# A change to a kernel

A Trainium2 kernel in Tile. Each change is traced through the code before it is run; then its result is given, and at the end why.

## The inputs

From the reference program:

~~~python
kernel_name = 'mk_seq_preln_d1_jaxref_r4_bfeaa9'
_drawn_inputs = setup_inputs
def setup_inputs(seed: int=0):
    np.random.seed(seed)
    _w = jnp.asarray
    def _L0_attn_setup():
        import jax, jax.numpy as jnp
        import numpy as np
        from jax import lax
        DIM = 256
        B, N = (4, 1024)
        def _rmsnorm(x, gamma):
            scale = jnp.asarray(x.shape[-1], x.dtype) ** 0.5
            norm = jnp.sqrt(jnp.sum(x * x, axis=-1, keepdims=True))
            return x / jnp.maximum(norm, 1e-12) * scale * gamma
        key = jax.random.key(seed)
        k1, k2 = jax.random.split(key)
        x = jax.random.normal(k1, (B, N, DIM), dtype=jnp.float32)
        w_qkva = jax.random.normal(k2, (3 * DIM, DIM), dtype=jnp.float32) * DIM ** (-0.5)
        gamma = jnp.ones((DIM,), dtype=jnp.float32)
        return {'x': x, 'w_qkva': w_qkva, 'gamma': gamma}
    _L0_attn_in = _L0_attn_setup()
    def _L0_ffn_setup():
        import jax, jax.numpy as jnp
        import numpy as np
        D_MODEL = 256
        HIDDEN = 1024
        NUM_ROUTED = 7
        TOP_K = 2
        def _swiglu(x_flat, wg, wu, wd):
            g = jnp.einsum('nd,edh->enh', x_flat, wg)
            u = jnp.einsum('nd,edh->enh', x_flat, wu)
            h = jax.nn.silu(g) * u
            return jnp.einsum('enh,ehd->end', h, wd)
        key = jax.random.key(seed)
        ks = jax.random.split(key, 8)
        s = 0.02
        return {'x': jax.random.normal(ks[0], (4, 512, D_MODEL), jnp.float32), 'router_w': jax.random.normal(ks[1], (NUM_ROUTED, D_MODEL), jnp.float32) * s, 'w_gate': jax.random.normal(ks[2], (NUM_ROUTED, D_MODEL, HIDDEN), jnp.float32) * s, 'w_up': jax.random.normal(ks[3], (NUM_ROUTED, D_MODEL, HIDDEN), jnp.float32) * s, 'w_down': jax.random.normal(ks[4], (NUM_ROUTED, HIDDEN, D_MODEL), jnp.float32) * s, 'sw_gate': jax.random.normal(ks[5], (1, D_MODEL, HIDDEN), jnp.float32) * s, 'sw_up': jax.random.normal(ks[6], (1, D_MODEL, HIDDEN), jnp.float32) * s, 'sw_down': jax.random.normal(ks[7], (1, HIDDEN, D_MODEL), jnp.float32) * s}
    _L0_ffn_in = _L0_ffn_setup()
    _d = {'L0_attn_x': _L0_attn_in['x'], 'L0_attn_w_qkva': _L0_attn_in['w_qkva'], 'L0_attn_gamma': _L0_attn_in['gamma'], 'L0_ffn_router_w': _L0_ffn_in['router_w'], 'L0_ffn_w_gate': _L0_ffn_in['w_gate'], 'L0_ffn_w_up': _L0_ffn_in['w_up'], 'L0_ffn_w_down': _L0_ffn_in['w_down'], 'L0_ffn_sw_gate': _L0_ffn_in['sw_gate'], 'L0_ffn_sw_up': _L0_ffn_in['sw_up'], 'L0_ffn_sw_down': _L0_ffn_in['sw_down']}
    _x0 = _d['L0_attn_x']
    _d['L0_attn_x'] = jax.random.normal(jax.random.fold_in(jax.random.key(seed), 1), (4, 1024, 256), dtype=_x0.dtype)
    del _x0
    return _d
def setup_inputs(seed=0):
    import zlib
    import numpy as np
    out = dict(_drawn_inputs(seed))
    spreads = {'L0_attn_gamma': (1.0, 0.2)}
    factors = {'L0_ffn_router_w': 4.691,
     'L0_ffn_w_gate': 3.991,
     'L0_ffn_w_up': 3.944,
     'L0_ffn_w_down': 3.948,
     'L0_ffn_sw_gate': 2.85,
     'L0_ffn_sw_up': 2.817,
     'L0_ffn_sw_down': 2.818}
    for name, (base, spread) in spreads.items():
        noise = np.random.default_rng([zlib.crc32(name.encode()), seed]).standard_normal(out[name].shape)
        drawn = base * np.exp(spread * noise) if base else spread * noise
        out[name] = jnp.asarray(drawn.astype(out[name].dtype))
    for name, factor in factors.items():
        out[name] = (out[name] * factor).astype(out[name].dtype)
    return out
~~~

## The kernel

This version passes the check below.

~~~python
from collections import deque
from contextlib import ExitStack
import concourse.bass as bass
import concourse.tile as tile
from concourse import mybir
from concourse.bass import ts
from concourse.masks import make_identity, make_upper_triangular
from concourse._compat import with_exitstack
FP = mybir.dt.float32
AF = mybir.ActivationFunctionType
ALU = mybir.AluOpType
AX = mybir.AxisListType
P = 128
LN_EPS = 1e-5
NORM2_MIN = 1e-24
@with_exitstack
def kernel_body(
    ctx: ExitStack,
    tc: tile.TileContext,
    x: bass.AP,
    w_qkva: bass.AP,
    gamma: bass.AP,
    router_w: bass.AP,
    w_gate: bass.AP,
    w_up: bass.AP,
    w_down: bass.AP,
    sw_gate: bass.AP,
    sw_up: bass.AP,
    sw_down: bass.AP,
    out: bass.AP,
):
    nc = tc.nc
    B, S, D = x.shape
    E, _, F = w_gate.shape
    ND = D // P
    NF = F // P
    NO = w_qkva.shape[0] // P
    TB = 512
    NT = TB // P
    BPB = S // TB
    NBLK = B * BPB
    NTILE = NBLK * NT
    EARLY = 5
    LAG = 4
    LA, NA = 512, 14
    LB, NB = 256, 5
    LC, NC = 128, 6
    NS = 1
    SLOTS = NA * LA + NB * LB + NC * LC
    NU = 2 * B * S // LC // 2
    places = [(b, j) for j in range(BPB) for b in range(B)]
    x_t = x.rearrange("b (j t p) d -> b j p t d", p=P, t=NT)
    out_t = out.rearrange("b (j t p) d -> b j p t d", p=P, t=NT)
    const = ctx.enter_context(tc.tile_pool(name="const", bufs=1))
    res = ctx.enter_context(tc.tile_pool(name="res", bufs=1))
    work = ctx.enter_context(tc.tile_pool(name="work", bufs=2))
    small = ctx.enter_context(tc.tile_pool(name="small", bufs=2))
    hp = ctx.enter_context(tc.tile_pool(name="hp", bufs=16))
    blk = ctx.enter_context(tc.tile_pool(name="blk", bufs=12))
    wp = ctx.enter_context(tc.tile_pool(name="wp", bufs=2))
    sp = ctx.enter_context(tc.tile_pool(name="sp", bufs=NF // 2))
    ps_mm = ctx.enter_context(tc.tile_pool(name="ps_mm", bufs=6, space=bass.MemoryType.PSUM))
    ps_o = ctx.enter_context(tc.tile_pool(name="ps_o", bufs=2, space=bass.MemoryType.PSUM))
    ordered = {mybir.EngineType.PE, mybir.EngineType.DVE, mybir.EngineType.Activation, mybir.EngineType.SP}
    ctx.enter_context(tc.manual_schedule(engines=ordered))
    xs = tc.dram_tile([SLOTS, D], FP, name="xs")
    ys = tc.dram_tile([SLOTS, D], FP, name="ys")
    FH = F // 2
    NP = NF // 2
    sums_of = tc.dram_tile([(E + 1) * NP, P, 4 * 2 * P], FP, name="sums_of")
    acc = [res.tile([P, NT, D], FP, tag=f"acc{s}", name=f"acc{s}") for s in range(NBLK)]
    xnT = [None] * NBLK
    full = [P, NTILE, E]
    oh = [res.tile(full, FP, tag=f"oh{k}", name=f"oh{k}") for k in range(2)]
    wt = [res.tile([P, NTILE], FP, tag=f"wt{k}", name=f"wt{k}") for k in range(2)]
    lg = res.tile(full, FP, tag="lg", name="lg")
    pre = res.tile(full, FP, tag="pre", name="pre")
    tot = res.tile([P, E, NTILE], FP, tag="tot", name="tot")
    mv2 = res.tile([P, NTILE, 2], FP, tag="mv2", name="mv2")
    roots = res.tile([P, NBLK + 2, 2 * NT], FP, tag="roots", name="roots")
    rstd = {}
    def load_x(s):
        b, j = places[s]
        nc.sync.dma_start(out=acc[s], in_=x_t[b, j])
    for t in range(NT):
        queue = nc.sync if t % 2 == 0 else nc.scalar
        queue.dma_start(out=acc[0][:, t, :], in_=x_t[0, 0][:, t, :])
    gam = const.tile([ND, P], FP, tag="gam", name="gam")
    nc.scalar.dma_start(out=gam, in_=gamma.rearrange("(c p) -> c p", p=P))
    wq = [blk.tile([P, NO // 2, D], FP, tag="blk", name=f"wq{k}") for k in range(2)]
    for k in range(2):
        nc.sync.dma_start(
            out=wq[k], in_=w_qkva.rearrange("(k o p) d -> k p o d", k=2, p=P)[k]
        )
    rw = work.tile([E, D], FP, tag="row", name="rw", bufs=8)
    nc.scalar.dma_start(out=rw, in_=router_w)
    for s in range(1, 4):
        load_x(s)
    def two_matrices(name, gate, up):
        t = wp.tile([P, 2, ND, F], FP, tag="wgu", name=f"wgu{name}")
        for k, w in enumerate((gate, up)):
            nc.sync.dma_start(out=t[:, k], in_=w.rearrange("(c p) f -> p c f", p=P))
        return t
    def third_matrix(name, down):
        t = wp.tile([P, NF, D], FP, tag="wd", name=f"wd{name}")
        nc.sync.dma_start(out=t, in_=down.rearrange("(c p) f -> p c f", p=P))
        return t
    shared = [two_matrices("_s", sw_gate[0], sw_up[0]), third_matrix("_s", sw_down[0])]
    for s in range(4, NBLK):
        load_x(s)
    ident = const.tile([P, P], FP, tag="ident", name="ident")
    make_identity(nc, ident)
    zero = const.tile([P, 1, D], FP, tag="zero", name="zero")
    nc.gpsimd.memset(zero, 0.0)
    zeros = nc.sync.dma_start(
        out=xs.rearrange("(p r) d -> p r d", p=P), in_=zero.to_broadcast([P, SLOTS // P, D])
    )
    nc.sync.dma_start(
        out=ys[SLOTS - (NC - NS) * LC :, :].rearrange("(p r) d -> p r d", p=P),
        in_=zero.to_broadcast([P, NC - NS, D]),
    )
    below = const.tile([P, P], FP, tag="below", name="below")
    make_upper_triangular(nc, below, val=1.0, diag=False)
    ones = const.tile([P, P], FP, tag="ones", name="ones")
    nc.gpsimd.memset(ones, 1.0)
    prio = const.tile([P, E], FP, tag="prio", name="prio")
    for e in range(E):
        nc.gpsimd.memset(prio[:, e : e + 1], float(E - e))
    step_i = const.tile([P, NU], mybir.dt.int32, tag="step_i", name="step_i")
    nc.gpsimd.iota(step_i, pattern=[[1, NU]], base=0, channel_multiplier=0)
    step = const.tile([P, NU], FP, tag="step", name="step")
    nc.gpsimd.tensor_copy(step, step_i)
    going = const.tile([P, E, NTILE], FP, tag="going", name="going")
    nc.gpsimd.memset(going, 1.0)
    nc.gpsimd.memset(going[:, :, 0:1], 0.0)
    def stats(s, mv, which):
        for t in range(NT):
            st = small.tile([P, 6], FP, tag="st", name=f"st{which}_{s}_{t}", bufs=4)
            nc.vector.bn_stats(st, acc[s][:, t, :])
            nc.vector.bn_aggr(mv[:, t, :], st)
    def normalized(s, t, mv, scale, which):
        xn = work.tile([P, D], FP, tag="row", name=f"xn{which}_{s}_{t}", bufs=8)
        nc.vector.tensor_scalar(
            xn, acc[s][:, t, :], mv[:, t, 0:1], scale[:, t : t + 1], ALU.subtract, ALU.mult
        )
        return xn
    def transposed(xn, s, which):
        dst = blk.tile([P, ND, TB], FP, tag="blk", name=f"T{which}_{s}")
        pts = [ps_mm.tile([P, TB], FP, tag="mm", name=f"pt{which}_{s}_{c}") for c in range(ND)]
        for t in range(NT):
            for c in range(ND):
                nc.tensor.transpose(pts[c][:, ts(t, P)], xn[t][:, ts(c, P)], ident)
        for c in range(ND):
            nc.scalar.copy(dst[:, c, :], pts[c])
        return dst
    xn1, hT, xn2, made, last = {}, {}, {}, {}, {}
    mv1 = {}
    def stats1(s):
        mv1[s] = small.tile([P, NT, 2], FP, tag="mv1", name=f"mv1_{s}", bufs=3)
        stats(s, mv1[s], 1)
    def norm(two, one):
        n = max(one - 2, 0) if one is not None else two
        root = roots[:, n if two is not None else NBLK + one]
        if two is not None:
            nc.vector.tensor_scalar_add(root[:, :NT], mv2[:, ts(two, NT), 1], LN_EPS)
        if one is not None:
            v = mv1[one][:, :, 1]
            nc.vector.tensor_scalar(root[:, NT:], v, LN_EPS, NORM2_MIN / D, ALU.add, ALU.mult)
            nc.vector.tensor_tensor(root[:, NT:], root[:, NT:], v, ALU.max)
        at = slice(0 if two is not None else NT, 2 * NT if one is not None else NT)
        nc.vector.reciprocal(root[:, at], root[:, at])
        nc.scalar.activation(root[:, at], root[:, at], AF.Sqrt)
        if two is not None:
            rstd[two] = root[:, :NT]
            mv = mv2[:, ts(two, NT), :]
            xn2[two] = [normalized(two, t, mv, rstd[two], 2) for t in range(NT)]
        if one is not None:
            xn1[one] = [normalized(one, t, mv1[one], root[:, NT:], 1) for t in range(NT)]
    def turn1(s):
        hT[s] = transposed(xn1.pop(s), s, 1)
    def qkva(s, c):
        b, j = places[s]
        ps = {}
        for k, part in ((2, "a"), (1, "kv"), (0, "q")):
            ps[part] = ps_mm.tile([P, TB], FP, tag="mm", name=f"{part}_{s}_{c}")
            for kc in range(ND):
                nc.tensor.matmul(
                    ps[part],
                    lhsT=wqT[:, kc, ts(k * ND + c, P)],
                    rhs=hT[s][:, kc, :],
                    start=(kc == 0),
                    stop=(kc == ND - 1),
                )
        a = hp.tile([P, TB], FP, tag="h", name=f"a_{s}_{c}")
        nc.scalar.activation(a, ps["a"], AF.Sigmoid)
        y = hp.tile([P, TB], FP, tag="h", name=f"y_{s}_{c}")
        nc.vector.tensor_tensor_scan(
            y, a, ps["kv"], 0.0 if j == 0 else last[b, c], ALU.mult, ALU.add
        )
        qy = hp.tile([P, TB], FP, tag="h", name=f"qy_{s}_{c}")
        nc.vector.tensor_mul(qy, ps["q"], y)
        if j + 1 < BPB:
            last[b, c] = const.tile([P, 1], FP, tag=f"last{b}_{c}", name=f"last{b}_{c}")
            nc.vector.tensor_copy(last[b, c], y[:, TB - 1 : TB])
        made[s, c] = qy
    def residual(s, c):
        qy = made.pop((s, c))
        pt = ps_o.tile([P, NT, P], FP, tag="o", name=f"pt_y{s}_{c}")
        for t in range(NT):
            nc.tensor.transpose(pt[:, t, :], qy[:, ts(t, P)], ident)
        nc.vector.tensor_add(acc[s][:, :, ts(c, P)], pt, acc[s][:, :, ts(c, P)])
    def stats2(s):
        stats(s, mv2[:, ts(s, NT), :], 2)
    def turn2(s):
        xnT[s] = transposed(xn2.pop(s), s, 2)
    def logits(s):
        pl = ps_o.tile([P, NT, E], FP, tag="o", name=f"pl_{s}")
        for t in range(NT):
            for c in range(ND):
                nc.tensor.matmul(
                    pl[:, t, :],
                    lhsT=xnT[s][:, c, ts(t, P)],
                    rhs=rwT[:, c, :],
                    start=(c == 0),
                    stop=(c == ND - 1),
                )
        nc.vector.tensor_copy(lg[:, ts(s, NT), :], pl)
    def weight_sums(e):
        w = shared[0] if e == E else two_matrices(f"_sum{e}", w_gate[e], w_up[e])
        kept = []
        for p in range(NP):
            t = sp.tile([P, 4, 2, P], FP, tag="s", name=f"s_sum{e}_{p}")
            lo, hi = ts(p, P), slice(FH + p * P, FH + (p + 1) * P)
            a11, a12 = w[:, :, 0, lo], w[:, :, 1, lo]
            a21, a22 = w[:, :, 0, hi], w[:, :, 1, hi]
            s1, s2, s3, s4 = (t[:, k] for k in range(4))
            nc.gpsimd.tensor_tensor(s1, a21, a22, ALU.add)
            nc.gpsimd.tensor_tensor(s3, a11, a21, ALU.subtract)
            nc.gpsimd.tensor_tensor(s2, s1, a11, ALU.subtract)
            nc.gpsimd.tensor_tensor(s4, a12, s2, ALU.subtract)
            nc.sync.dma_start(
                out=sums_of[e * NP + p], in_=t.rearrange("p k m f -> p (k m f)")
            )
            kept.append(t)
        return kept
    def route(g, first, n):
        at = slice(first, first + n)
        part = [P, n, E]
        prio_b = prio.unsqueeze(1).broadcast_to(part)
        def largest(logits, k):
            m = small.tile([P, n], FP, tag=f"m{k}", name=f"m{k}_{g}")
            nc.vector.tensor_reduce(m, logits, AX.X, ALU.max)
            hot = oh[k][:, at, :]
            nc.vector.tensor_tensor(hot, logits, m.unsqueeze(2).broadcast_to(part), ALU.is_equal)
            nc.vector.tensor_mul(hot, hot, prio_b)
            mp = small.tile([P, n], FP, tag=f"mp{k}", name=f"mp{k}_{g}")
            nc.vector.tensor_reduce(mp, hot, AX.X, ALU.max)
            nc.vector.tensor_tensor(hot, hot, mp.unsqueeze(2).broadcast_to(part), ALU.is_equal)
            return m, hot
        m1, oh1 = largest(lg[:, at, :], 0)
        rest = small.tile(part, FP, tag="rest", name=f"rest_{g}")
        nc.vector.scalar_tensor_tensor(rest, oh1, -3.0e38, lg[:, at, :], ALU.mult, ALU.add)
        yield
        m2, oh2 = largest(rest, 1)
        dm = small.tile([P, n], FP, tag="dm", name=f"dm_{g}")
        nc.vector.tensor_sub(dm, m1, m2)
        nc.scalar.activation(wt[0][:, at], dm, AF.Sigmoid)
        nc.scalar.activation(wt[1][:, at], dm, AF.Sigmoid, scale=-1.0)
        both = small.tile(part, FP, tag="both", name=f"both_{g}")
        nc.vector.tensor_add(both, oh1, oh2)
        yield
        yield
        for what, lhsT in (("pre", below), ("tot", ones)):
            ps = ps_o.tile(part, FP, tag="o", name=f"p{what}_{g}")
            nc.tensor.matmul(ps, lhsT=lhsT, rhs=both, start=True, stop=True)
            if what == "pre":
                nc.vector.tensor_copy(pre[:, at, :], ps)
            else:
                nc.vector.tensor_copy(tot[:, :, at].rearrange("p e t -> p t e"), ps)
    def row(name, shape=None):
        shape = shape or [P, E]
        if shape[0] == P and len(shape) == 3 and shape[1] * shape[2] > D // 4:
            return work.tile(shape, FP, tag="row", name=name, bufs=8)
        return small.tile(shape, FP, tag=name, name=name, bufs=1)
    def scan(name, src, keep, shape):
        flat = (lambda v: v.rearrange("p a b -> p (a b)")) if len(shape) == 3 else (lambda v: v)
        t = row(name, shape)
        nc.vector.tensor_tensor_scan(flat(t), flat(keep), flat(src), 0.0, ALU.mult, ALU.add)
        return t
    def over(name, n, size, first, k):
        bounds = row(f"{name}_b", [P, k])
        nc.vector.tensor_scalar(bounds, step[:, :k], float(size), float(first), ALU.mult, ALU.add)
        cmp = row(f"{name}_c", [P, E, k])
        nc.vector.tensor_tensor(
            cmp,
            n.unsqueeze(2).broadcast_to([P, E, k]),
            bounds.unsqueeze(1).broadcast_to([P, E, k]),
            ALU.is_gt,
        )
        r = row(name)
        nc.vector.tensor_reduce(r, cmp, AX.X, ALU.add)
        return r
    def owner(name, ends, k):
        cmp = row(f"{name}_c", [P, k, E])
        nc.vector.tensor_tensor(
            cmp,
            ends.unsqueeze(1).broadcast_to([P, k, E]),
            step[:, :k].unsqueeze(2).broadcast_to([P, k, E]),
            ALU.is_le,
        )
        r = row(name, [P, k])
        nc.vector.tensor_reduce(r, cmp, AX.X, ALU.add)
        nc.vector.tensor_scalar_min(r, r, float(E - 1))
        whole = small.tile([P, k], mybir.dt.int32, tag=f"{name}_i", name=f"{name}_i", bufs=1)
        nc.vector.tensor_copy(whole, r)
        return whole
    to, own = [], {}
    def places_of_tokens():
        upto = scan("upto", tot, going, [P, E, NTILE])
        count = row("count")
        nc.vector.tensor_copy(count, upto[:, :, NTILE - 1])
        c = over("c", count, LC, 0, NU)
        yield
        half_c = over("half_c", c, 2, 1, NU // 2)
        odd = row("odd")
        nc.vector.scalar_tensor_tensor(odd, half_c, -2.0, c, ALU.mult, ALU.add)
        nodd = row("nodd", [P, 1])
        nc.vector.tensor_reduce(nodd, odd, AX.X, ALU.add)
        nc.vector.tensor_scalar(nodd, nodd, E - 0.5, None, ALU.is_gt)
        nc.vector.tensor_add(c[:, E - 1 : E], c[:, E - 1 : E], nodd)
        yield
        def ends(name, v):
            e = scan(f"{name}_end", v, ones[:, :E], [P, E])
            s = row(f"{name}_start")
            nc.vector.tensor_sub(s, e, v)
            return s, e
        def granted(name, v, n, over=None):
            s, e = ends(f"{name}_want", v)
            if over is not None:
                nc.vector.tensor_scalar(s, s, over, None, ALU.add)
            g = row(name)
            nc.vector.tensor_scalar(g, s, -1.0, float(n), ALU.mult, ALU.add)
            nc.vector.tensor_scalar_max(g, g, 0.0)
            nc.vector.tensor_tensor(g, g, v, ALU.min)
            return g, e[:, E - 1 : E]
        fa = over("fa", c, 4, 3, NU // 4)
        three = row("three")
        nc.vector.scalar_tensor_tensor(three, fa, -4.0, c, ALU.mult, ALU.add)
        nc.vector.tensor_scalar(three, three, 2.5, None, ALU.is_gt)
        na, all_ = granted("na", fa, NA)
        more_, _ = granted("na3", three, NA, all_)
        nc.vector.tensor_add(na, na, more_)
        sa, ea = ends("na", na)
        left = row("left")
        nc.vector.scalar_tensor_tensor(left, na, -4.0, c, ALU.mult, ALU.add)
        nc.vector.tensor_scalar_max(left, left, 0.0)
        nb, _ = granted("nb", over("fb", left, 2, 1, NU // 2), NB)
        sb, eb = ends("nb", nb)
        yield
        last_ = row("last")
        nc.vector.scalar_tensor_tensor(last_, nb, -2.0, left, ALU.mult, ALU.add)
        sc, ec = ends("nc", last_)
        base = row("base")
        nc.vector.tensor_scalar_mul(base, sa, float(LA))
        bound = [row("bound0"), row("bound1")]
        nc.vector.tensor_scalar_mul(bound[0], na, float(LA))
        nc.vector.scalar_tensor_tensor(bound[1], nb, float(LB), bound[0], ALU.mult, ALU.add)
        shift = [row("shift0"), row("shift1")]
        at_b = row("at_b")
        nc.vector.tensor_scalar(at_b, sb, float(LB), float(NA * LA), ALU.mult, ALU.add)
        nc.vector.tensor_sub(at_b, at_b, bound[0])
        nc.vector.tensor_sub(shift[0], at_b, base)
        at_c = row("at_c")
        nc.vector.tensor_scalar(
            at_c, sc, float(LC), float(NA * LA + NB * LB), ALU.mult, ALU.add
        )
        nc.vector.tensor_sub(at_c, at_c, bound[1])
        nc.vector.tensor_sub(shift[1], at_c, at_b)
        yield
        def wide(v):
            return v.unsqueeze(1).broadcast_to(full)
        nc.vector.tensor_sub(upto, upto, tot)
        rank = row("rank", full)
        nc.vector.tensor_add(rank, pre, upto.rearrange("p e t -> p t e"))
        slot = row("slot", full)
        nc.vector.tensor_add(slot, rank, wide(base))
        for k in range(2):
            more = row("more", full)
            nc.vector.tensor_tensor(more, rank, wide(bound[k]), ALU.is_ge)
            nc.vector.tensor_mul(more, more, wide(shift[k]))
            nc.vector.tensor_add(slot, slot, more)
            if k == 0:
                yield
        for k in range(2):
            nc.vector.tensor_mul(oh[k], oh[k], slot)
            r = row(f"slot{k}", [P, NTILE])
            nc.vector.tensor_reduce(r, oh[k], AX.X, ALU.add)
            whole = res.tile([P, NTILE], mybir.dt.int32, tag=f"to{k}", name=f"to{k}")
            nc.vector.tensor_copy(whole, r)
            to.append(whole)
        yield
        own["a"] = owner("own_a", ea, NA)
        own["b"] = owner("own_b", eb, NB)
        own["c"] = owner("own_c", ec, NC)
        taken = small.tile([P, 1], mybir.dt.int32, tag="taken", name="taken", bufs=1)
        nc.vector.tensor_copy(taken, ec[:, E - 1 : E])
        own["taken"] = taken
    sent = []
    def behind(later, earlier):
        wait = mybir.DependencyInfo(mybir.DependencyClass.Sync, mybir.DependencyReason.DATA)
        tc.add_manual_dep(later.ins, earlier.ins.name, wait)
    def scatter(q):
        s, t = divmod(q, NT)
        xn = work.tile([P, D], FP, tag="row", name=f"xo_{q}", bufs=8)
        nc.vector.tensor_scalar(
            xn, acc[s][:, t, :], mv2[:, q, 0:1], rstd[s][:, t : t + 1], ALU.subtract, ALU.mult
        )
        for k in range(2):
            ins = nc.gpsimd.indirect_dma_start(
                out=xs,
                out_offset=bass.IndirectOffsetOnAxis(ap=to[k][:, q : q + 1], axis=0),
                in_=xn,
                in_offset=None,
            )
            tc.declare_no_dep(ins.ins, group="slots", reason="rows of different slots")
            tc.add_to_no_dep_group("slots", ins.ins)
            behind(ins, zeros)
            sent.append(ins)
        if t == NT - 1:
            scattered.add(s)
            sums_back(s)
    scattered, sums = set(), {}
    def sums_back(s):
        if s in scattered and s in sums:
            nc.vector.tensor_copy(acc[s], sums.pop(s))
    class Job:
        n = TB
        n_hidden, n_output = NF, NT
        turn_at = NF - 2
        out_after = range(NF)
        common = None
        def load_weights(self):
            pass
        def load_rows(self):
            pass
        def load_sums(self, p):
            pass
        def load_last(self):
            pass
        def turn(self):
            pass
        def end(self):
            pass
        def tile(self, pool, shape, tag, what):
            if self.common is None:
                return pool.tile(shape, FP, tag=tag, name=f"{what}{self.name}")
            if what not in self.common:
                self.common[what] = pool.tile(shape, FP, tag=tag, name=f"{what}_spare")
            return self.common[what]
        def hidden(self, f):
            n = self.n
            if f == 0:
                self.h = []
            ps = []
            for m, what in enumerate("gu"):
                ps.append(ps_mm.tile([P, TB], FP, tag="mm", name=f"{what}_{self.name}_{f}"))
                for c in range(ND):
                    nc.tensor.matmul(
                        ps[-1][:, :n],
                        lhsT=self.w[0][:, m, c, ts(f, P)],
                        rhs=self.x[:, c, :n],
                        start=(c == 0),
                        stop=(c == ND - 1),
                    )
            self.swiglu(*ps, f, n)
        def swiglu(self, pg, pu, f, n):
            sg = self.tile(hp, [P, TB], "h", f"sg{f}")
            nc.scalar.activation(sg[:, :n], pg[:, :n], AF.Silu)
            h = self.tile(hp, [P, TB], "h", f"h{f}")
            nc.vector.tensor_mul(h[:, :n], pu[:, :n], sg[:, :n])
            self.h.append(h)
        def output(self, t):
            po = ps_o.tile([P, D], FP, tag="o", name=f"o_{self.name}_{t}")
            for f in range(NF):
                nc.tensor.matmul(
                    po,
                    lhsT=self.h[f][:, ts(t, P)],
                    rhs=self.w[1][:, f, :],
                    start=(f == 0),
                    stop=(f == NF - 1),
                )
            self.take(po, t)
    class Shared(Job):
        def __init__(self, s):
            self.s, self.name, self.w = s, f"s{s}", shared
            if s == EARLY - 1:
                self.turn_at = self.n_hidden - 1
        x = property(lambda self: xnT[self.s])
        def swiglu(self, pg, pu, f, n):
            sg = hp.tile([P, TB], FP, tag="h", name=f"sg_{self.name}_{f}")
            nc.scalar.activation(sg, pg, AF.Sigmoid)
            nc.vector.tensor_mul(sg, pg, sg)
            h = hp.tile([P, TB], FP, tag="h", name=f"h_{self.name}_{f}")
            nc.vector.tensor_mul(h, pu, sg)
            self.h.append(h)
        def take(self, po, t):
            s = self.s
            if t == 0:
                self.sum = acc[s] if s in scattered else None
                if self.sum is None:
                    self.sum = blk.tile([P, NT, D], FP, tag="blk", name=f"sum{s}")
            nc.vector.tensor_add(self.sum[:, t, :], po, acc[s][:, t, :])
            if self.sum is not acc[s] and t == NT - 1:
                sums[s] = self.sum
                sums_back(s)
    class Big(Job):
        n_hidden, turn_at, out_after = 2 * NP, NP + 1, range(0, 2 * NP, 2)
        def token_sums(self):
            half = self.n // 2
            t = blk.tile([P, 4, TB // 2], FP, tag="blk", name=f"t_{self.name}")[:, :, :half]
            b11, b12 = self.x[:, 0, :half], self.x[:, 0, half : self.n]
            b21, b22 = self.x[:, 1, :half], self.x[:, 1, half : self.n]
            nc.vector.tensor_sub(t[:, 0], b12, b11)
            nc.vector.tensor_sub(t[:, 1], b22, t[:, 0])
            nc.vector.tensor_sub(t[:, 2], b22, b12)
            nc.vector.tensor_sub(t[:, 3], b21, t[:, 1])
            self.b = {"11": b11, "21": b21, "22": b22}
            self.b.update((f"t{k + 1}", t[:, k]) for k in range(4))
        def product(self, to, p, a, b, more=False):
            lo, hi = ts(p, P), slice(FH + p * P, FH + (p + 1) * P)
            for m in range(2):
                w = self.w[0][:, m]
                if a[0] == "s":
                    lhsT = self.sums_[p][:, int(a[1]) - 1, m]
                else:
                    lhsT = {"11": w[:, 0, lo], "12": w[:, 1, lo], "22": w[:, 1, hi]}[a]
                nc.tensor.matmul(
                    to[:, m, :],
                    lhsT=lhsT,
                    rhs=self.b[b],
                    start=not more and m == 0,
                    stop=True,
                    skip_group_check=True,
                )
        def bank(self, what, p):
            t = ps_mm.tile([P, 2, TB // 2], FP, tag="mm", name=f"{what}_{self.name}_{p}")
            return t[:, :, : self.n // 2]
        def row(self, what, p):
            t = hp.tile([P, 2, TB // 2], FP, tag="h", name=f"{what}_{self.name}_{p}")
            return t[:, :, : self.n // 2]
        def first(self, p):
            c11, s2t2 = self.bank("c11", p), self.bank("st", p)
            self.product(c11, p, "11", "11")
            self.product(s2t2, p, "s2", "t2")
            v = self.row("v", p)
            nc.scalar.copy(v, s2t2)
            nc.vector.tensor_add(v, c11, v)
            self.c11[p], self.v[p] = c11, v
        def hidden(self, k):
            p, second = divmod(k, 2)
            half, n = self.n // 2, self.n
            if k == 0:
                self.h, self.c11, self.v, self.part = [None] * NF, {}, {}, {}
                self.first(0)
            if not second:
                c12, c21 = self.bank("c12", p), self.bank("c21", p)
                self.product(c12, p, "s1", "t1")
                self.product(c21, p, "s3", "t3")
                lo, hi = (
                    blk.tile([P, 2, TB], FP, tag="blk", name=f"gu{r}_{self.name}_{p}")
                    for r in range(2)
                )
                w = self.row("w", p)
                nc.vector.tensor_add(w, c12, self.v[p])
                nc.vector.tensor_add(hi[:, :, half:n], c21, w)
                self.part[p] = c12, c21, lo, hi
                if p + 1 < NP:
                    self.first(p + 1)
                if p:
                    self.finish(p - 1)
            else:
                c12, c21, lo, hi = self.part[p]
                c11 = self.c11[p]
                self.product(c11, p, "12", "21", more=True)
                self.product(c12, p, "s4", "22", more=True)
                self.product(c21, p, "22", "t4", more=True)
                nc.scalar.copy(lo[:, :, :half], c11)
                nc.vector.tensor_add(lo[:, :, half:n], c12, self.v[p])
                nc.vector.tensor_add(hi[:, :, :half], c21, self.v[p])
                if p + 1 == NP:
                    self.finish(p)
        def finish(self, p):
            n = self.n
            for r, gu in enumerate(self.part.pop(p)[2:]):
                f = p + r * NP
                sg = hp.tile([P, TB], FP, tag="h", name=f"sg_{self.name}_{f}")
                self.silu(sg[:, :n], gu[:, 0, :n])
                h = hp.tile([P, TB], FP, tag="h", name=f"h_{self.name}_{f}")
                nc.vector.tensor_mul(h[:, :n], gu[:, 1, :n], sg[:, :n])
                self.h[f] = h
        def silu(self, to, g):
            nc.scalar.activation(to, g, AF.Silu)
        def sums_from(self, p, e):
            if p == 0:
                self.sums_ = []
            t = sp.tile([P, 4, 2, P], FP, tag="s", name=f"s_{self.name}_{p}")
            nc.sync.dma_start(out=t.rearrange("p k m f -> p (k m f)"), in_=e)
            self.sums_.append(t)
    class Late(Big):
        def __init__(self, s, before):
            self.s, self.name, self.before = s, f"s{s}", before
            if s == NBLK - 1:
                self.out_after = (2, 4, 6)
        x = property(lambda self: xnT[self.s])
        def load_weights(self):
            if self.before:
                self.w = self.before.w
            else:
                self.w = [two_matrices("_l", sw_gate[0], sw_up[0])]
        def load_sums(self, p):
            if self.before:
                self.sums_ = self.before.sums_
            else:
                self.sums_from(p, sums_of[E * NP + p])
        def load_last(self):
            if not self.before:
                self.w.append(third_matrix("_l", sw_down[0]))
        def turn(self):
            self.token_sums()
        def take(self, po, t):
            nc.vector.tensor_add(acc[self.s][:, t, :], po, acc[self.s][:, t, :])
            arrived(self.s, t)
    class Routed(Job):
        def __init__(self, name, kind, at, n, first):
            self.name, self.kind, self.at, self.n = f"_{name}", kind, at, n
            self.nt = self.n_output = n // P
            self.rows = slice(first, first + n)
            self.done = False
        def load_weights(self):
            own_ = own[self.kind]
            self.e = nc.sync.value_load(
                own_[0:1, self.at : self.at + 1], min_val=0, max_val=E - 1
            )
            w = self.tile(wp, [P, 2, ND, F], "wgu", "wgu")
            for m, matrix in enumerate((w_gate, w_up)):
                nc.sync.dma_start(
                    out=w[:, m],
                    in_=matrix[bass.ds(self.e, 1)].rearrange("e (c p) f -> p (e c) f", p=P),
                )
            self.w = [w]
        def load_rows(self):
            self.xr = self.tile(blk, [P, NT, D], "blk", "x")
            load = nc.sync.dma_start(
                out=self.xr[:, : self.nt, :],
                in_=xs[self.rows, :].rearrange("(p t) d -> p t d", t=self.nt),
            )
            if self is routed[0]:
                for ins in sent:
                    behind(load, ins)
        def load_last(self):
            wd = self.tile(wp, [P, NF, D], "wd", "wd")
            nc.sync.dma_start(
                out=wd, in_=w_down[bass.ds(self.e, 1)].rearrange("e (c p) f -> p (e c) f", p=P)
            )
            self.w.append(wd)
        def turn(self):
            self.x = self.tile(blk, [P, ND, TB], "blk", "xT")
            for c in range(ND):
                pt = ps_o.tile([P, TB], FP, tag="o", name=f"pt_x{self.name}_{c}")
                for t in range(self.nt):
                    nc.tensor.transpose(pt[:, ts(t, P)], self.xr[:, t, ts(c, P)], ident)
                nc.scalar.copy(self.x[:, c, : self.n], pt[:, : self.n])
        def take(self, po, t):
            if t == 0:
                self.y = self.tile(blk, [P, NT, D], "blk", "y")
            nc.scalar.copy(self.y[:, t, :], po)
        def end(self):
            nc.sync.dma_start(
                out=ys[self.rows, :].rearrange("(p t) d -> p t d", t=self.nt),
                in_=self.y[:, : self.nt, :],
            )
            self.done = True
    class Large(Routed, Big):
        def load_sums(self, p):
            at = sums_of[bass.ds(self.e * NP + p, 1)]
            self.sums_from(p, at.rearrange("e p r -> p (e r)"))
        def turn(self):
            super().turn()
            self.token_sums()
    class Small(Routed):
        n_hidden, turn_at = F // TB, F // TB - 1
        def __init__(self, *args):
            super().__init__(*args)
            self.n_output = 2
        def whole(self):
            self.load_rows()
            self.load_weights()
            self.load_last()
            self.turn()
            for f in range(self.n_hidden):
                self.hidden(f)
            for t in range(self.n_output):
                self.output(t)
            self.end()
        def hidden(self, f):
            if f == 0:
                self.h = []
            ps = []
            for m, what in enumerate("gu"):
                ps.append(ps_mm.tile([P, TB], FP, tag="mm", name=f"{what}_{self.name}_{f}"))
                for c in range(ND):
                    nc.tensor.matmul(
                        ps[-1],
                        lhsT=self.x[:, c, :P],
                        rhs=self.w[0][:, m, c, ts(f, TB)],
                        start=(c == 0),
                        stop=(c == ND - 1),
                    )
            self.swiglu(*ps, f, TB)
        def output(self, t):
            if t == 0:
                rows, self.h = self.h, []
                for k, h in enumerate(rows):
                    pt = ps_o.tile([P, TB], FP, tag="o", name=f"pt_h{self.name}_{k}")
                    for f in range(TB // P):
                        nc.tensor.transpose(pt[:, ts(f, P)], h[:, ts(f, P)], ident)
                    hT_ = self.tile(hp, [P, TB], "h", f"hT{k}")
                    nc.scalar.copy(hT_, pt)
                    self.h += [hT_[:, ts(f, P)] for f in range(TB // P)]
            else:
                super().output(0)
    def spare_blocks(jobs):
        taken = nc.values_load(own["taken"][0:1, 0:1], min_val=0, max_val=NC)
        with tc.If(taken > jobs[0].at, preferred_fallthrough_block=False):
            for job in jobs:
                job.whole()
    def pieces(jobs):
        before = None
        def load(job, after):
            after.load_rows()
            after.load_weights()
            if not isinstance(job, Big):
                for p in range(NP):
                    after.load_sums(p)
        for n, job in enumerate(jobs):
            after = jobs[n + 1] if n + 1 < len(jobs) else Job()
            if after is not routed[0] and job not in spare:
                load(job, after)
            left = before.n_output if before else 0
            for f in range(job.n_hidden):
                job.hidden(f)
                if f == job.turn_at:
                    after.turn()
                if isinstance(job, Big) and f % 2 and after is not routed[0]:
                    after.load_sums(f // 2)
                yield
                last_f = f + 1 == job.n_hidden
                while left and (last_f or f in job.out_after):
                    before.output(before.n_output - left)
                    left -= 1
                    if not left:
                        before.end()
                        if job in spare:
                            spare_blocks(spare[job])
                            load(job, after)
                        if after is not routed[0]:
                            after.load_last()
                    yield
                    if not last_f:
                        break
            if not before and after is not routed[0]:
                after.load_last()
            before = job
        for t in range(before.n_output):
            before.output(t)
            if t + 1 == before.n_output:
                before.end()
            yield
    def gather(q, k):
        yg = work.tile([P, D], FP, tag="row", name=f"yg{q}_{k}", bufs=8)
        nc.gpsimd.indirect_dma_start(
            out=yg,
            out_offset=None,
            in_=ys,
            in_offset=bass.IndirectOffsetOnAxis(ap=to[k][:, q : q + 1], axis=0),
        )
        return yg
    def add_rows(q):
        s, t = divmod(q, NT)
        for k in range(2):
            yg = gather(q, k)
            nc.vector.scalar_tensor_tensor(
                acc[s][:, t, :], yg, wt[k][:, q : q + 1], acc[s][:, t, :], ALU.mult, ALU.add
            )
    stats1(0)
    norm(None, 0)
    gamT = const.tile([P, ND], FP, tag="gamT", name="gamT")
    pt = ps_o.tile([P, TB], FP, tag="o", name="pt_gam")
    nc.tensor.transpose(pt[:, :ND], gam, ident[:ND, :ND])
    nc.scalar.copy(gamT, pt[:, :ND])
    wqT = const.tile([P, ND, NO * P], FP, tag="wqT", name="wqT")
    for o in range(0, NO, 3):
        for c in range(ND):
            pt = ps_mm.tile([P, TB], FP, tag="mm", name=f"pt_w{c}_{o}")
            for k in range(3):
                nc.tensor.transpose(pt[:, ts(k, P)], wq[o // 3][:, k, ts(c, P)], ident)
            nc.scalar.mul(wqT[:, c, o * P : (o + 3) * P], pt[:, : 3 * P], gamT[:, c : c + 1])
    turn1(0)
    rwT = const.tile([P, ND, E], FP, tag="rwT", name="rwT")
    for c in range(ND):
        pt = ps_o.tile([P, TB], FP, tag="o", name=f"pt_rw{c}")
        nc.tensor.transpose(pt[:, :E], rw[:, ts(c, P)], ident[:E, :E])
        nc.vector.tensor_copy(rwT[:, c, :], pt[:, :E])
    stats1(1)
    norm(None, 1)
    early = [Shared(s) for s in range(EARLY)]
    late = []
    for s in range(EARLY, NBLK):
        late.append(Late(s, late[-1] if late else None))
    a = [Large(f"a{k}", "a", k, LA, k * LA) for k in range(NA)]
    b = [Routed(f"b{k}", "b", k, LB, NA * LA + k * LB) for k in range(NB)]
    c = [Small(f"c{k}", "c", k, LC, NA * LA + NB * LB + k * LC) for k in range(NC)]
    tiles = {}
    c, rest = c[:NS], c[NS:]
    for job in rest:
        job.common = tiles
    spare = {b[0]: rest[:2], b[1]: rest[2:]}
    routed = [*c, b[0]]
    routed += [x for pair in zip(b[1:], a) for x in pair] + a[NB - 1 :]
    work_left = pieces(early + routed + late)
    def fill(n):
        for _ in range(n):
            next(work_left)
            next(routing, None)
    def drain():
        for _ in routing:
            next(work_left)
    groups = {4: (0, 4 * NT), 7: (4 * NT, 3 * NT), NBLK: (7 * NT, NT)}
    routing = iter(())
    for s in range(NBLK + 1):
        if s < NBLK:
            qkva(s, 0)
        else:
            fill(2)
        if s > 0:
            turn2(s - 1)
        if s < NBLK:
            qkva(s, 1)
        else:
            fill(1)
        if s > 0:
            logits(s - 1)
        if s in groups:
            drain()
            routing = route(s, *groups[s])
        if s < NBLK:
            residual(s, 0)
        if s + 1 < NBLK:
            turn1(s + 1)
        if s + 2 < NBLK:
            stats1(s + 2)
        if 1 < s < NBLK:
            fill(1)
        if s < NBLK:
            residual(s, 1)
            stats2(s)
            norm(s, s + 2 if s + 2 < NBLK else None)
        if 1 < s < NBLK:
            fill(1)
        if s < NBLK:
            kept = weight_sums(s)
    drain()
    routing = places_of_tokens()
    drain()
    routed[0].load_weights()
    routed[0].load_last()
    for q in range(NTILE):
        scatter(q)
        if q % 8:
            fill(1)
    routed[0].load_rows()
    due = {(s, t): 2 if s >= EARLY else 1 for s in range(NBLK) for t in range(NT)}
    def arrived(s, t):
        due[s, t] -= 1
        b, j = places[s]
        if s == NBLK - 1:
            if not due[s, t]:
                nc.sync.dma_start(out=out_t[b, j][:, t, :], in_=acc[s][:, t, :])
        elif not any(due[s, k] for k in range(NT)):
            nc.sync.dma_start(out=out_t[b, j], in_=acc[s])
    waiting = deque(range(NTILE))
    n = 0
    for _ in work_left:
        if not routed[-1].done:
            continue
        n += 1
        if n > LAG:
            for _ in range(2 if n % 8 == 0 else 1):
                if waiting:
                    q = waiting.popleft()
                    add_rows(q)
                    arrived(*divmod(q, NT))
    while waiting:
        q = waiting.popleft()
        add_rows(q)
        arrived(*divmod(q, NT))
_INS = [
    "L0_attn_x",
    "L0_attn_w_qkva",
    "L0_attn_gamma",
    "L0_ffn_router_w",
    "L0_ffn_w_gate",
    "L0_ffn_w_up",
    "L0_ffn_w_down",
    "L0_ffn_sw_gate",
    "L0_ffn_sw_up",
    "L0_ffn_sw_down",
]
_OUTS = [((4, 1024, 256), "float32")]
def kernel(**inputs):
    import numpy as _np
    import concourse.bacc as _bacc
    import concourse.tile as _tile
    from concourse import mybir as _mybir
    from concourse.bass_utils import run_bass_kernel_spmd as _run
    nc = _bacc.Bacc("TRN2", target_bir_lowering=False, num_devices=1)
    arrays, args = {}, []
    for name in _INS:
        a = _np.ascontiguousarray(inputs[name])
        arrays[f"in_{name}_dram"] = a
        args.append(nc.dram_tensor(f"in_{name}_dram", a.shape, _mybir.dt.from_np(a.dtype), kind="ExternalInput").ap())
    for i, (shape, dtype) in enumerate(_OUTS):
        dt = _mybir.dt.from_np(_np.dtype(dtype))
        args.append(nc.dram_tensor(f"out_{i}_dram", shape, dt, kind="ExternalOutput").ap())
    with _tile.TileContext(nc) as tc:
        kernel_body(tc, *args)
    r = _run(nc, [arrays], core_ids=[0])
    got = tuple(r.results[0][f"out_{i}_dram"] for i in range(len(_OUTS)))
    return got[0]
~~~

## The check

Each version is built for the chip and then run in the instruction-level simulator with its race detector on. The run must end, and the outputs must be finite and agree with the reference within bounds. A version can fail by a data race, a semaphore race, a deadlock, NaN or inf, wrong values, a read of memory that it has not written, or a refusal by the build. The simulator fills memory that was never written with NaN and refuses most reads of bytes that still belong to an earlier tile. Tile gives a tile its slot at its first write; tiles of one tag take their slots in the order in which the code first writes them, while other ready work may be reordered; a deadlock over slots is found when the kernel is built. The race detector takes semaphore waits and drains, with what follows from them, as order. Queue order serves between TensorE's matmuls and transposes, except in the row-tile case below; on another engine it does not order a compute instruction's write after an earlier compute instruction's read, whatever the distance. It also counts as data races, when nothing orders them, two engines on one PSUM bank and 32-partition quadrant, reads included; two matmuls from different row tiles of one tiling mode into one bank and quadrant; and two Pool instructions in which different Q7 cores both read or both write the same 16 partitions, the cores being counted from each operand's start partition. A wait on an engine's compute instruction covers its earlier compute instructions. Most reads of SBUF or PSUM bytes last written under another tensor's name are refused, padding included.

## Change 1, to the kernel above

~~~diff
--- before.py
+++ after.py
@@ -744,7 +744,7 @@
                     after.load_sums(p)
         for n, job in enumerate(jobs):
             after = jobs[n + 1] if n + 1 < len(jobs) else Job()
-            if after is not routed[0] and job not in spare:
+            if after is not routed[0]:
                 load(job, after)
             left = before.n_output if before else 0
             for f in range(job.n_hidden):
@@ -760,9 +760,9 @@
                     left -= 1
                     if not left:
                         before.end()
-                        if job in spare:
-                            spare_blocks(spare[job])
-                            load(job, after)
+                        if before is routed[-1]:
+                            for jobs_ in rest[:2], rest[2:]:
+                                spare_blocks(jobs_)
                         if after is not routed[0]:
                             after.load_last()
                     yield
@@ -824,9 +824,7 @@
     c, rest = c[:NS], c[NS:]
     for job in rest:
         job.common = tiles
-    spare = {b[0]: rest[:2], b[1]: rest[2:]}
-    routed = [*c, b[0]]
-    routed += [x for pair in zip(b[1:], a) for x in pair] + a[NB - 1 :]
+    routed = [x for pair in zip(c + b, a) for x in pair] + a[NS + NB :]
     work_left = pieces(early + routed + late)
     def fill(n):
         for _ in range(n):
~~~

### Trace

1. The hunks, in order.
- Hunk 1: every `load(job, after)` except the one for `routed[0]` now stands at the top of `job`, including for b0 and b1. Tags touched: `blk`, `wgu` (2 slots), `s`.
- Hunk 2: both `spare_blocks` calls move into the job whose `before` is `routed[-1]`, after `before.end()` and ahead of `after.load_last()`. The `tc.If` bodies take `wgu`, `wd`, `blk`, `h`, `mm`, `o`.
- Hunk 3: `spare` goes and `routed` is reordered.

2. The new job order. `c + b` is c0, b0..b4, six jobs, zipped with a0..a5, and `a[NS + NB :]` is a6..a13. The list is c0, a0, b0, a1, b1, a2, b2, a3, b3, a4, b4, a5, a6..a13, 20 jobs. The old list had 1 + 1 + 8 + 10 = 20, so the count agrees. `routed[0]` is still c0 and `routed[-1]` is still a13. `late` is Late(5), Late(6), Late(7). The spare blocks therefore run inside `job` = Late(5), with `after` = Late(6). The name `spare` has no remaining reader.

3. Does c0 followed by a0 work? At the top of c0, `load` writes a0's rows and `wgu`, and since c0 is not `Big` it also loads four `s` tiles. The `s` tag has `bufs=NF // 2` = 4. The earlier `s_sum` tiles are freed by their DMA to `sums_of`, which depends on no routed job. `wgu` holds c0 and a0, two of two. This trip closes.

4. Do the middle trips work? At the top of a0, b0's `wgu` takes c0's slot, whose readers were all written in c0's `hidden`. At the top of b0, a1's sums reuse slots that a0's products have finished reading in code order. These loads wait only on earlier instructions.

5. Where inside Late(5) does the If fall? `before` is a13 with `n_output` 4, and `out_after` is `range(0, 8, 2)`. The outputs come after f = 0, 2, 4, 6, so `left` reaches 0 at f = 6. The first `tc.If` is traced after `hidden(6)` and before `hidden(7)`.

6. How many `wgu` slots are live at that point?
- a13's tile: last read in a13's `hidden(7)`, so it is releasable.
- `wgu_l`, loaded at the top of a13 by `two_matrices("_l", ...)`: read by `hidden(7)` and, through `self.w = self.before.w`, by Late(6) and Late(7).
- Late(6) allocates none.

One slot is free for `wgu_spare`. The same count holds for `wd`: `wd_l` is live, and a13's `wd` was last read by `output(3)` just before the If. Both close.

7. How many `mm` slots (`bufs=6`, one bank each) are held across the If? `hidden(6)` has p = 3, `second` false, and writes `c12` and `c21` for p = 3. `c11` for p = 3 was written by `first(3)` at k = 4. All three are written again and read in `hidden(7)`, as in `self.product(c11, p, "12", "21", more=True)`. `s2t2` was released after `nc.scalar.copy(v, s2t2)`. Three slots are held and three remain. `Small.hidden(f)` needs a pair, released after `swiglu`, and the next pair can wait inside the block. No cycle arises here.

8. Does `h` (`bufs=16`) fit?
- Held across the If: `self.h` from `finish(0)`, `finish(1)`, `finish(2)`, six tiles read by Late(5)'s outputs during Late(6). `v` for p = 3 is also held, read in `hidden(7)`. That makes 7.
- a13's eight `h` tiles are freed by `output(3)`.
- The spare tiles are sg0, h0, sg1, h1, hT0, hT1. Each is common to both Ifs and stays live, which makes 6.

The total is 13 of 16.

9. Does `blk` (`bufs=12`) fit?
- Held: `xnT[5]` (read in `hidden(7)` as b21, b22), `xnT[6]`, `xnT[7]`, `t_s5`, `t_s6` (from `after.turn()` at f = 5), and `lo`, `hi` of p = 3. `hi` is written at k = 6. `lo` is first written at k = 7, so it has no slot yet. That makes 6.
- a13's `y` is released after its store, which is traced before the If.
- The spares add x, xT, y.

The total is 9 of 12. One ordering point remains: `lo` is created before the spare tiles but written after them, and slots follow first write, so it blocks nothing.

10. Are `ys` rows read before the spares write them? `a13.end()` sets `done`, and the Ifs are traced before the next `yield`. The first `gather` needs `n > LAG`, so it is traced later and reads `ys` as a tracked DRAM tile. Rows of a skipped block were zeroed at the start.

11. Are the open PSUM groups disturbed? The Trainium skill, "PSUM — Partial Sum Buffer", says a first matmul clears the written-bits of its own bank only. `c11`, `c12`, `c21` stay live in their own banks, so the spares' `start=True` matmuls land elsewhere.

12. Do the spares' `xs` reads follow the scatters? Only c0's load carries `behind(load, ins)`. The sync queue waits there, and every later row load is issued behind it under `manual_schedule`.

13. Weighing. No slot count exceeds its pool and no read precedes its writer. The riskiest new access is the If placed between `hidden(6)` and `hidden(7)` with three `mm` banks held. `bufs=6` on `ps_mm` closes it. The forecast is a pass.

Verdict before the run: it passes the check (chance of passing: 66 in 100).

### Result

The version deadlocked.

~~~text
DeadlockException: Deadlock detected!
Tile g__c1_0_6691 (needed by I-6667, BassTileConditionalBlock from kernel.py::734) is waiting for a slot of tag 'mm' of pool 'ps_mm' (bufs=6); only 3 of that tag's slots are held (by c11_s5_3_6582, c12_s5_3_6623, c21_s5_3_6624), but this control-flow block can't start until as many are free as its body uses.
If the tiles on a line above must be live at the same time, raise bufs= for their tag or give some of them another tag.
  line 933, in kernel: with _tile.TileContext(nc) as tc:
~~~

## Trying a fix

The message names `g__c1_0`, first `mm` tile of the `tc.If` body in `spare_blocks`. Of six `mm` slots, `c11`, `c12` and `c21` of Late(5), p = 3, hold three; the block needs all that its body uses free before it starts. Two spare jobs write eight `mm` tiles, so three free slots are too few. Hunk 2 puts the block after a13's last output. Late(5)'s `out_after` is `range(0, 8, 2)`, so that output follows `hidden(6)`; `hidden(7)`, which releases the three, comes after the block. Step 7 counted the three correctly, but let later pairs wait inside the block. The block needs a point without open banks. Each earlier `hidden(k)` leaves at least a `c11` open; only after `hidden(7)` is none held, so the last output belongs there.

~~~diff
--- before.py
+++ after.py
@@ -610,5 +610,5 @@
         def __init__(self, s, before):
             self.s, self.name, self.before = s, f"s{s}", before
-            if s == NBLK - 1:
+            if s in (EARLY, NBLK - 1):
                 self.out_after = (2, 4, 6)
         x = property(lambda self: xnT[self.s])
~~~

Late(5) now emits a13's outputs after f = 2, 4, 6 and 7, so both blocks follow `hidden(7)` with all six `mm` slots releasable. At the block `h` holds Late(5)'s eight tiles plus six spares, 14 of 16; `blk` needs about six of 12. The risk is `h` inside `hidden(7)`: a13's eight tiles outlive it, but TensorE can run `output(3)` without the last `h` tile, as in Late(7). A pass is likely. Chance of passing: 83 in 100.

The patched version passed the check.

The run confirms that the build orders both blocks once they follow `hidden(7)` and that the `h` tiles, which the forecast doubted, close; the patched version was not run on a chip. The patch cures the fault for the check: the block starts with no `mm` tile held. All of the change stays. Given up are the earlier places of a13's four outputs, after f = 0, 2, 4 and 6, and with the last of them the place of the blocks ahead of `hidden(7)`. The runs show that three free `mm` slots are too few and that six are enough; a point with a single bank held, as after `hidden(5)`, was not tried.

## Why change 1 failed

The deciding rule is printed in the message: a control-flow block whose tiles of a tag hold no slot yet starts only when as many slots of that tag are free as its whole body uses. That the body frees each pair again did not let it start with three free slots. The count is at most all the slots that the tag has: the two bodies write eight and twelve `mm` tiles, and in the patched version six slots are enough for each. Before the change the Ifs stood in b0 and b1, plain `Routed` jobs whose `hidden` ends each pair in `swiglu`, so no `mm` tile was held across the block.

On a chip. The build stops while the instructions are being ordered, so no program exists and nothing reaches a chip.

The trace in hindsight. Step 5 found the place and step 7 counted the three held tiles correctly, but step 7 then closed wrongly: "`Small.hidden(f)` needs a pair, released after `swiglu`, and the next pair can wait inside the block. No cycle arises here." It assumed without checking that a conditional block can start with fewer free slots than its body uses and recycle them inside.

The printed code gave the warning. The passing kernel keyed `spare` to `b[0]` and `b[1]`, jobs that hold no `mm` tile across a `yield`. `Big.hidden` issues `self.first(p + 1)` ahead of time while `p + 1 < NP`, and uses the banks of p = 3 again in `hidden(7)`.

Step 13 repeats the error: `bufs=6` does not close the risk. The build of the failing version stopped on `mm`. The patched version shows that the other tags close with the block after `hidden(7)`; it does not test the counts of steps 8 and 9 at the earlier place.

To carry over. When a change moves a `tc.If`, list for each tag the tiles written before the block and last read after it. Compare the remaining slots with the slots of that tag that the whole body uses, at most all that the tag has, not with what one step of the body needs at a time.
